# A change to a kernel

A Trainium2 kernel in Tile. Each change is traced through the code before it is run; then its result is given, and at the end why.

## The inputs

From the reference program:

~~~python
kernel_name = 'mk_adj_preln_d4_adj_256_105b7a'
~~~

The reference program's inputs, by name, type and shape:

~~~text
x: float32 [16, 1024, 256]
adj: int32 [1024, 1024]
L0_gnn_W: float32 [256, 256]
L0_gnn_a: float32 [512, 1]
L1_gnn_W: float32 [256, 256]
L1_gnn_a: float32 [512, 1]
L2_gnn_w_qkv: float32 [256, 768]
L2_gnn_ln1_g: float32 [256]
L2_gnn_ln1_b: float32 [256]
L2_gnn_ln2_g: float32 [256]
L2_gnn_ln2_b: float32 [256]
L2_gnn_w1: float32 [256, 256]
L2_gnn_b1: float32 [256]
L2_gnn_w2: float32 [256, 256]
L2_gnn_b2: float32 [256]
L3_gnn_W: float32 [4, 256, 64]
L3_gnn_a: float32 [4, 128]
~~~

## The kernel

This version passes the check below. Parts that the changes do not touch are left out, as marked.

~~~python
import heapq
import itertools
from collections import defaultdict
from contextlib import ExitStack
import concourse.bass as bass
import concourse.tile as tile
from concourse import mybir
from concourse.masks import make_identity
from concourse._compat import with_exitstack
F32 = mybir.dt.float32
BF16 = mybir.dt.bfloat16
U8 = mybir.dt.uint8
I32 = mybir.dt.int32
AF = mybir.ActivationFunctionType
ALU = mybir.AluOpType
AX = mybir.AxisListType
PSUM = bass.MemoryType.PSUM
P = 128
MASKED = -(2.0**100)
START = 3.0e38
EPS = 1e-5
H2 = 8
GAT_HIGH, GAT_LOW = 2.0**45, 2.0**-45
INV_HIGH, INV_LOW = 2.0**80, 2.0**-90
def rows(w):
    return w.rearrange("(k p) f -> p k f", p=P)
def flat(a):
    return a.rearrange("f o -> (f o)")
def one_row(v):
    return v.rearrange("(o f) -> o f", o=1)
def general_path(tc, x, adj, l0_w, l0_a, l1_w, l1_a, w_qkv, ln1_g, ln1_b, ln2_g, ln2_b, w1, b1, w2, b2, l3_w, l3_a, out):
    nc = tc.nc
    B, N, C = x.shape
    NT, KC, HALF = N // P, C // P, 512
    NH, TH = N // HALF, HALF // P
# ... lines 36 to 38 left out
    with ExitStack() as ctx:
        const = ctx.enter_context(tc.tile_pool(name="g_const", bufs=1))
        state = ctx.enter_context(tc.tile_pool(name="g_state", bufs=1))
        work = ctx.enter_context(tc.tile_pool(name="g_work", bufs=2))
        small = ctx.enter_context(tc.tile_pool(name="g_small", bufs=2))
        ps_sc = ctx.enter_context(tc.tile_pool(name="g_ps_sc", bufs=2, space=PSUM))
        ps_tp = ctx.enter_context(tc.tile_pool(name="g_ps_tp", bufs=2, space=PSUM))
        ps_mm = ctx.enter_context(tc.tile_pool(name="g_ps_mm", bufs=2, space=PSUM))
        ident = const.tile([P, P], F32, name="g_ident")
        make_identity(nc, ident)
        minus_half = const.tile([P, NT], F32, name="g_minus_half")
        nc.vector.memset(minus_half, -0.5)
        def spread(v, name):
            t = const.tile([P, v.shape[0]], F32, name=name)
            nc.scalar.dma_start(out=t, in_=one_row(v).to_broadcast([P, v.shape[0]]))
            return t
        def gat_weights(w_heads, a1s, a2s, name):
            heads = len(w_heads)
            hs = C // heads
            wx = const.tile([P, KC, C + heads], F32, name=f"{name}_wx")
            wd = const.tile([P, KC, heads], F32, name=f"{name}_wd")
            for h in range(heads):
                nc.scalar.dma_start(out=wx[:, :, h * hs : (h + 1) * hs], in_=rows(w_heads[h]))
            for h in range(heads):
                for a, to in ((a1s[h], wx[:, :, C + h]), (a2s[h], wd[:, :, h])):
                    ab = work.tile([P, hs], F32, tag="ab", name="g_ab")
                    nc.scalar.dma_start(out=ab, in_=one_row(a).to_broadcast([P, hs]))
                    for k in range(KC):
                        scr = work.tile([P, hs], F32, tag="ab", name="g_scr")
# ... lines 68 to 78 left out
        mask_nz = const.tile([P, NT, N], BF16, name="g_mask_nz")
        mask_pos = const.tile([P, NT, N], BF16, name="g_mask_pos")
        for t in range(NT):
            at = work.tile([P, N], I32, tag="u", name="g_at")
# ... lines 83 to 85 left out
        qkv_sb = const.tile([P, KC, 3 * C], F32, name="g_qkv")
        nc.scalar.dma_start(out=qkv_sb, in_=rows(w_qkv))
        w1_sb = const.tile([P, KC, C], F32, name="g_w1")
        nc.scalar.dma_start(out=w1_sb, in_=rows(w1))
        w2_sb = const.tile([P, KC, C], F32, name="g_w2")
        nc.scalar.dma_start(out=w2_sb, in_=rows(w2))
        b1_sb = const.tile([P, KC, 1], F32, name="g_b1")
        nc.scalar.dma_start(out=b1_sb, in_=b1.rearrange("(k p o) -> p k o", p=P, o=1))
        g1_sb, be1_sb = spread(ln1_g, "g_g1"), spread(ln1_b, "g_be1")
        g2_sb, be2_sb = spread(ln2_g, "g_g2"), spread(ln2_b, "g_be2")
        b2_sb = spread(b2, "g_b2")
        def norm_stats(src):
            stats = small.tile([P, NT, 2], F32, tag="stats", name="g_stats")
            for t in range(NT):
                st = small.tile([P, 6], F32, tag="bn", name="g_st")
                nc.vector.bn_stats(st, src[:, t, :])
                nc.vector.bn_aggr(stats[:, t, :], st)
            r = small.tile([P, NT], F32, tag="rstd", name="g_rstd")
            nc.gpsimd.tensor_scalar(r, stats[:, :, 1], EPS, None, ALU.add)
            nc.gpsimd.tensor_tensor(r, r, minus_half, ALU.pow)
            return stats, r
        def transpose_rows(src, dst, t, func):
            tp = ps_tp.tile([P, KC, P], F32, tag="tp", name="g_tp")
            for k in range(KC):
                nc.tensor.transpose(tp[:, k, :], src[:, k * P : (k + 1) * P], ident)
            nc.scalar.activation(dst[:, :, t * P : (t + 1) * P], tp, func)
        def project(dst, lhsT, rhs):
            for k in range(KC):
                nc.tensor.matmul(dst, lhsT=lhsT[:, k, :], rhs=rhs[:, k, :], start=(k == 0), stop=(k == KC - 1))
        def layer_of(xb, layer):
# ... lines 116 to 123 left out
            hT = state.tile([P, KC, N], F32, tag="hT", name="g_hT")
            y = state.tile([P, NT, C], F32, tag="y", name="g_y")
            for t in range(NT):
                xn = work.tile([P, C], F32, tag="xn", name="g_xn")
# ... lines 128 to 131 left out
            if layer == 2:
                qT = state.tile([P, KC, N], F32, tag="qT", name="g_qT")
                kT = state.tile([P, KC, N], F32, tag="kT", name="g_kT")
                for m in range(2 * KC):
                    for n in range(NH):
                        cols = slice(n * HALF, (n + 1) * HALF)
                        pm = ps_mm.tile([P, HALF], F32, tag="mm", name="g_pm")
                        project(pm, qkv_sb[:, :, m * P : (m + 1) * P], hT[:, :, cols])
                        nc.scalar.copy((qT, kT)[m // KC][:, m % KC, cols], pm)
            v = state.tile([P, NT, C + H3], F32, tag="v", name="g_v")
            for t in range(NT):
                pm = ps_mm.tile([P, HALF], F32, tag="mm", name="g_pm")
                project(pm[:, :width], hT[:, :, t * P : (t + 1) * P], wx)
                nc.scalar.copy(v[:, t, :width], pm[:, :width])
            for h in range(heads):
                if layer != 2:
                    dps = ps_sc.tile([P, N], F32, tag="sc", name="g_dps")
# ... lines 149 to 155 left out
                    dst = work.tile([P, N], F32, tag="dst", name="g_dst")
                    nc.scalar.copy(dst, dps)
                for t in range(NT):
                    u = work.tile([P, N], F32, tag="u", name="g_u")
                    top = small.tile([P, 1], F32, tag="top", name="g_top")
                    neg = small.tile([P, 2], F32, tag="neg", name="g_neg")
                    total = small.tile([P, 1], F32, tag="total", name="g_total")
                    if layer == 2:
                        r0, k = (h * D2) % P, (h * D2) // P
                        sc = ps_sc.tile([P, N], F32, tag="sc", name="g_sc")
# ... lines 166 to 175 left out
                    else:
# ... lines 177 to 180 left out
                        t1 = work.tile([P, N], F32, tag="t1", name="g_t1")
# ... lines 182 to 186 left out
                    pT = work.tile([P, NT, P], F32, tag="pT", name="g_pT")
                    for n in range(NH):
                        tp = ps_tp.tile([P, TH, P], F32, tag="tp", name="g_tpp")
# ... lines 190 to 193 left out
                    av = ps_mm.tile([P, HALF], F32, tag="mm", name="g_av")
                    for j in range(NT):
                        nc.tensor.matmul(av[:, :hs], lhsT=pT[:, j, :], rhs=v[:, j, cols], start=(j == 0), stop=(j == NT - 1))
                    inv = small.tile([P, 1], F32, tag="inv", name="g_inv")
# ... lines 198 to 208 left out
            else:
                for t in range(NT):
                    e = work.tile([P, C], F32, tag="xn", name="g_e")
# ... lines 212 to 215 left out
        def feed_forward(xb, y):
            stats, r = norm_stats(y)
            xT = state.tile([P, KC, N], F32, tag="qT", name="g_xT")
            uT = state.tile([P, KC, N], F32, tag="kT", name="g_uT")
# ... lines 220 to 225 left out
            for m in range(KC):
                for n in range(NH):
                    cols = slice(n * HALF, (n + 1) * HALF)
                    pm = ps_mm.tile([P, HALF], F32, tag="mm", name="g_pm")
                    project(pm, w1_sb[:, :, m * P : (m + 1) * P], xT[:, :, cols])
                    nc.scalar.activation(uT[:, m, cols], pm, AF.Relu, bias=b1_sb[:, m, :])
            for t in range(NT):
                pm = ps_mm.tile([P, HALF], F32, tag="mm", name="g_pm")
# ... lines 234 to 241 left out
        with tc.For_i(0, B, 1) as b:
            xb = state.tile([P, NT, C], F32, tag="x", name="g_x")
            nc.sync.dma_start(out=xb, in_=x[bass.ds(b, 1)].rearrange("o (t p) c -> p (o t) c", p=P))
            for layer in range(4):
                layer_of(xb, layer)
            nc.sync.dma_start(out=out[bass.ds(b, 1)].rearrange("o (t p) c -> p (o t) c", p=P), in_=xb)
def fast_path(tc, bad, x, adj, l0_w, l0_a, l1_w, l1_a, w_qkv, ln1_g, ln1_b, ln2_g, ln2_b, w1, b1, w2, b2, l3_w, l3_a, out):
    nc = tc.nc
    B, N, C = x.shape
    assert B % 2 == 0 and B > 2
    NT, KC, HALF = N // P, C // P, 512
    NH, TH = N // HALF, HALF // P
    D2 = C // H2
    SCALE2 = 1.0 / float(D2) ** 0.5
    H3, _, HS3 = l3_w.shape
    ALPHA = {0: 0.01, 1: 0.2, 3: 0.2}
    HEADS = {0: 1, 1: 1, 2: H2, 3: H3}
    QUAD = P // D2
    ctx = ExitStack()
    with ctx:
        const = ctx.enter_context(tc.tile_pool(name="const", bufs=1))
        state = ctx.enter_context(tc.tile_pool(name="state", bufs=2))
        work = ctx.enter_context(tc.tile_pool(name="work", bufs=2))
        small = ctx.enter_context(tc.tile_pool(name="small", bufs=2))
        ps_sc = ctx.enter_context(tc.tile_pool(name="ps_sc", bufs=2, space=PSUM))
        ps_acc = ctx.enter_context(tc.tile_pool(name="ps_acc", bufs=2, space=PSUM))
        ps_mm = ctx.enter_context(tc.tile_pool(name="ps_mm", bufs=2, space=PSUM))
        ctx.enter_context(tc.manual_schedule())
        xs = {}
        def load_x(b):
            xs[b] = state.tile([P, NT, C], F32, tag="x", name=f"x{b}", bufs=3)
            for n in range(NH):
                ts = slice(n * TH, (n + 1) * TH)
                nc.sync.dma_start(out=xs[b][:, ts, :], in_=x[b, n * HALF : (n + 1) * HALF, :].rearrange("(t p) c -> p t c", p=P))
        load_x(0)
        ident = const.tile([P, P], F32, name="ident")
        make_identity(nc, ident)
        ident_b = const.tile([P, P], BF16, name="ident_b")
        nc.vector.tensor_copy(ident_b, ident)
        minus_half = const.tile([P, 1], F32, name="minus_half")
        nc.vector.memset(minus_half, -0.5)
        def spread(v, name):
            t = const.tile([P, v.shape[0]], F32, name=name)
            nc.sync.dma_start(out=t, in_=one_row(v).to_broadcast([P, v.shape[0]]))
            return t
        def gat_weights(eng, w_heads, a, alpha, name):
            heads = len(w_heads)
            hs = C // heads
            wx = const.tile([P, KC, C + 3 * heads], F32, name=f"{name}_wx")
            for h in range(heads):
                eng.dma_start(out=wx[:, :, h * hs : (h + 1) * hs], in_=rows(w_heads[h]))
            ab = work.tile([P, 2 * C], F32, tag="p", name="ab", bufs=9)
            eng.dma_start(out=ab, in_=one_row(a).to_broadcast([P, 2 * C]))
            def fill(h):
                for half, uses in ((0, ((0, alpha - 1.0),)), (1, ((1, 1.0 - alpha), (2, alpha)))):
                    for part, factor in uses:
                        for k in range(KC):
                            col = C + part * heads + h
                            scr = work.tile([P, HALF], F32, tag="elu", name="scr", bufs=1)
                            nc.vector.scalar_tensor_tensor(
                                scr[:, :hs], wx[:, k, h * hs : (h + 1) * hs], factor,
                                ab[:, (2 * h + half) * hs : (2 * h + half + 1) * hs], ALU.mult, ALU.mult,
                                accum_out=wx[:, k, col : col + 1],
                            )
            return wx, [lambda h=h: fill(h) for h in range(heads)]
        wx0, fill0 = gat_weights(nc.scalar, [l0_w], flat(l0_a), ALPHA[0], "l0")
        edges = [state.tile([P, 2, N], I32, tag="big", name="edges", bufs=4) for _ in range(NT // 2)]
        for t in range(NT):
            nc.sync.dma_start(out=edges[t // 2][:, t % 2, :], in_=adj[t * P : (t + 1) * P, :])
        load_x(1)
        wx1, fill1 = gat_weights(nc.sync, [l1_w], flat(l1_a), ALPHA[1], "l1")
        wx3, fill3 = gat_weights(
            nc.sync, [l3_w[h] for h in range(H3)], l3_a.rearrange("h a -> (h a)"), ALPHA[3], "l3"
        )
        qkv_sb = const.tile([P, KC, 3 * C], F32, name="qkv_sb")
        nc.sync.dma_start(out=qkv_sb, in_=rows(w_qkv))
        load_x(2)
        w1_sb = const.tile([P, KC, C], F32, name="w1_sb")
        nc.sync.dma_start(out=w1_sb, in_=rows(w1))
        w2_sb = const.tile([P, KC, C], F32, name="w2_sb")
        nc.sync.dma_start(out=w2_sb, in_=rows(w2))
        b1_sb = const.tile([P, KC, 1], F32, name="b1_sb")
        nc.sync.dma_start(out=b1_sb, in_=b1.rearrange("(k p o) -> p k o", p=P, o=1))
        g1_sb, be1_sb = spread(ln1_g, "g1_sb"), spread(ln1_b, "be1_sb")
        g2_sb, be2_sb = spread(ln2_g, "g2_sb"), spread(ln2_b, "be2_sb")
        b2_sb = spread(b2, "b2_sb")
        WX = {0: wx0, 1: wx1, 2: qkv_sb[:, :, 2 * C :], 3: wx3}
        mask_nz = const.tile([P, NT, N], U8, name="mask_nz")
        mask_pos = const.tile([P, NT, N], U8, name="mask_pos")
        degree = const.tile([P, 2, NT], F32, name="degree")
        MASKS = ((ALU.not_equal, mask_nz), (ALU.is_gt, mask_pos))
        flags = state.tile([P, NT * C], F32, tag="y", name="flags").bitcast(BF16)
        def mask_of(which, t):
            op, mask = MASKS[which]
            m = flags[:, (t % 4) * N : (t % 4 + 1) * N]
            nc.vector.tensor_scalar(
                m, edges[t // 2][:, t % 2, :], 0.0, 0.0, op, ALU.add, accum_out=degree[:, which, t : t + 1]
            )
            tp = ps_mm.tile([P, NT, P], BF16, tag="mm", name="tp_mask")
            for j in range(NT):
                nc.tensor.transpose(tp[:, j, :], m[:, j * P : (j + 1) * P], ident_b)
            nc.scalar.copy(mask[:, :, t * P : (t + 1) * P], tp)
        gat_seen = const.tile([P, 2, 3 * B], F32, name="gat_seen")
        inv_seen = const.tile([P, 2, B], F32, name="inv_seen")
        stages_t = [const.tile([P, HALF], F32, name=f"turned{i}") for i in range(2)]
        for st in stages_t:
            nc.gpsimd.memset(st, 0.0)
        turned = [0]
        queue = []
        clock = [0.0]
        number = itertools.count()
        def later(delay, fn, pe=0.0, dve=0.0):
            heapq.heappush(queue, (clock[0] + delay, next(number), fn, pe, dve))
        def step():
            due_at, _, fn, pe, dve = heapq.heappop(queue)
            clock[0] = max(clock[0], due_at) + pe
            fn()
            return pe, dve
        def side_work(most_pe, most_dve):
            pe = dve = 0.0
            while queue and queue[0][0] <= clock[0] and pe < most_pe and dve < most_dve:
                more_pe, more_dve = step()
                pe, dve = pe + more_pe, dve + more_dve
        def chain(*steps):
            def link(i):
                delay, fn, pe, dve, free = steps[i]
                def run():
                    if free is not None and not free():
                        later(0.5, run, 0.0, 0.0)
                        return
                    fn()
                    if i + 1 < len(steps):
                        link(i + 1)
                later(delay * haste[0], run, pe, dve)
            link(0)
        haste = [1.0]
        class Ring:
            def __init__(self, bufs, make):
                self.bufs, self.make, self.open = bufs, make, []
            def free(self):
                return len(self.open) < self.bufs or not self.open[-self.bufs][0]
            def take(self):
                assert self.free()
                self.open.append([True])
                return self.make(), self.open[-1]
        rings = {
            "xn": Ring(3, lambda: work.tile([P, C], F32, tag="xn", name="xn", bufs=3)),
            "hT": Ring(4, lambda: state.tile([P, KC, HALF], F32, tag="hT", name="hT", bufs=4)),
        }
        class Stage:
            def __init__(self, layer, b):
                self.layer, self.b, self.ready, self.next = layer, b, False, None
                self.done = 0
                self.heads = HEADS[layer]
                self.hs = C // self.heads
                self.began = False
            def begin(self):
                if self.began:
                    return
                self.began = True
                L = self.layer
                self.hT, self.hT_open = {}, {}
# ... lines 404 to 408 left out
                self.v = state.tile([P, NT, self.heads, self.hs + 1], F32, tag=f"v{place}", name="v", bufs=1)
                if L == 2:
                    self.qT = state.tile([P, KC, N], F32, tag="big", name="qT", bufs=4)
                    self.kT = state.tile([P, KC, N], F32, tag="big", name="kT", bufs=4)
                    self.inv = small.tile([P, NH * 2 * 2, TH, 2], F32, tag="inv2", name="inv2")
                    nc.gpsimd.memset(self.v[:, :, :, self.hs], 1.0)
                else:
                    self.e = small.tile([P, NT, 3 * self.heads], F32, tag="e", name="e", bufs=4)
                if L in (2, 3):
                    self.y = state.tile([P, NT, C], F32, tag="y", name="y")
        def stats_of(src):
            st = small.tile([P, 6], F32, tag="bn", name="st", bufs=3)
            nc.vector.bn_stats(st, src)
            stats = small.tile([P, 2], F32, tag="stats", name="stats", bufs=10)
            nc.vector.bn_aggr(stats, st)
            r = small.tile([P, 1], F32, tag="rstd", name="rstd", bufs=10)
            nc.gpsimd.tensor_scalar(r, stats[:, 1:2], EPS, None, ALU.add)
            nc.gpsimd.tensor_tensor(r, r, minus_half, ALU.pow)
            return stats[:, 0:1], r
        def affine(y, m, r, g, b):
            nc.scalar.activation(y, y, AF.Identity, scale=-1.0, bias=m)
            nc.vector.scalar_tensor_tensor(y, y, r, g, ALU.mult, ALU.mult)
            nc.gpsimd.tensor_tensor(y, b, y, ALU.subtract)
        def transpose_rows(src, dst, t, func, scale=1.0):
            tp = ps_mm.tile([P, KC, P], F32, tag="mm", name="tp")
            for k in range(KC):
                nc.tensor.transpose(tp[:, k, :], src[:, k * P : (k + 1) * P], ident)
            nc.scalar.activation(dst[:, :, t * P : (t + 1) * P], tp, func, scale=scale)
        def project(dst, lhsT, rhs):
            for k in range(KC):
                nc.tensor.matmul(dst, lhsT=lhsT[:, k, :], rhs=rhs[:, k, :], start=(k == 0), stop=(k == KC - 1))
        def way_in(s, t, delay):
            s.begin()
            box = {}
            def stats():
                box["m"], box["r"] = stats_of(xs[s.b][:, t, :])
            def norm():
                xn, box["xn_open"] = rings["xn"].take()
                box["xn"] = xn
                if s.layer in (0, 3):
                    nc.scalar.activation(xn, xs[s.b][:, t, :], AF.Identity, scale=-1.0, bias=box["m"])
                    return
                nc.vector.tensor_scalar(xn, xs[s.b][:, t, :], box["m"], box["r"], ALU.subtract, ALU.mult)
                if s.layer == 2:
                    nc.vector.tensor_scalar(s.y[:, t, :], xn, 0.0, None, ALU.max)
            n, i = t // TH, t % TH
            def turn():
                if i == 0:
                    s.hT[n], s.hT_open[n] = rings["hT"].take()
                transpose_rows(box["xn"], s.hT[n], i, AF.Relu, -1.0 if s.layer in (0, 3) else 1.0)
                box["xn_open"][0] = False
            def values():
                w = WX[s.layer]
                width = w.shape[2]
                pm = ps_mm.tile([P, HALF], F32, tag="mm", name="pm")
                project(pm[:, :width], s.hT[n][:, :, i * P : (i + 1) * P], w)
                heads = pm[:, :C].rearrange("p (h d) -> p h d", h=s.heads)
                if s.layer == 2:
                    nc.scalar.copy(s.v[:, t, :, : s.hs], heads)
                    return
                scale = s.e[:, t, 2 * s.heads :]
                if s.layer in (0, 3):
                    nc.scalar.activation(s.e[:, t, :], pm[:, C:width], AF.Exp, scale=box["r"])
                    both = small.tile([P, s.heads], F32, tag="both", name="both", bufs=3)
                    nc.vector.tensor_scalar(both, scale, box["r"], None, ALU.mult)
                    scale = both
                else:
                    nc.scalar.activation(s.e[:, t, :], pm[:, C:width], AF.Exp)
                if s.heads == 1:
                    nc.scalar.activation(s.v[:, t, 0, :C], pm[:, :C], AF.Identity, scale=scale)
                else:
                    nc.vector.tensor_tensor(
                        s.v[:, t, :, : s.hs], heads, scale.unsqueeze(2).to_broadcast([P, s.heads, s.hs]), ALU.mult
                    )
            def last():
                values()
                s.done += 1
                if s.layer == 2 and i == TH - 1:
                    for m in range(2 * KC):
                        later(0.5 * m, lambda m=m: queries_keys(s, m, n), 1.7)
                elif i == TH - 1:
                    s.hT_open[n][0] = False
                    if s.done == NT:
                        later(1.0, lambda: see_gat(s))
            chain(
                (delay, stats, 0.0, 0.6, None),
                (3.0, norm, 0.0, (0.0, 0.4, 0.7, 0.0)[s.layer], rings["xn"].free),
                (4.0, turn, 0.2, 0.0, rings["hT"].free if i == 0 else lambda: n in s.hT),
                (3.0, last, 0.9, 0.4 if s.layer == 3 else 0.0, lambda: s.done == t),
            )
        def queries_keys(s, m, n):
            cols = slice(n * HALF, (n + 1) * HALF)
            pm = ps_mm.tile([P, HALF], F32, tag="mm", name="pm")
            project(pm, qkv_sb[:, :, m * P : (m + 1) * P], s.hT[n])
            dst = (s.qT, s.kT)[m // KC][:, m % KC, cols]
            nc.scalar.copy(dst, pm)
            if m == 2 * KC - 1:
                s.hT_open[n][0] = False
                s.ready = n == NH - 1
        def see_gat(s):
            H = s.heads
            s.ready = True
            i = {0: 0, 1: B, 3: 2 * B}[s.layer] + s.b
            if H == 1:
                nc.gpsimd.tensor_copy(s.v[:, :, :, s.hs], s.e[:, :, 2 * H :])
            nc.vector.tensor_reduce(gat_seen[:, 0, i : i + 1], s.e, AX.XY, ALU.add)
            nc.vector.tensor_reduce(gat_seen[:, 1, i : i + 1], s.e[:, :, H : 2 * H], AX.XY, ALU.min)
        def gat_front(s, n, h, box):
            H = s.heads
            mask = mask_nz if s.layer == 0 else mask_pos
            cols = slice(n * HALF, (n + 1) * HALF)
            def spread_source():
                rp = ps_sc.tile([P, HALF], F32, tag="sc", name="rp")
                for i in range(TH):
                    nc.tensor.matmul(
                        rp[:, i * P : (i + 1) * P], lhsT=s.e[:, n * TH + i, h : h + 1].to_broadcast([P, P]),
                        rhs=ident, start=True, stop=True,
                    )
                box["r"] = work.tile([P, HALF], F32, tag="r", name="r", bufs=2)
                nc.scalar.copy(box["r"], rp)
            def weights(j):
                if j % 2 == 0:
                    box[j // 2] = work.tile([P, 2, HALF], F32, tag="p", name="p", bufs=9)
                nc.vector.scalar_tensor_tensor(
                    box[j // 2][:, j % 2, :], box["r"], s.e[:, j, H + h : H + h + 1], mask[:, j, cols], ALU.max, ALU.mult
                )
            return [spread_source] + [lambda j=j: weights(j) for j in range(NT)]
        def gat_back(s, n, h, box):
            def group(i, part, parts):
                if part == 0:
                    box["av"] = ps_acc.tile([P, HALF], F32, tag="acc", name="av")
                av = box["av"]
                each = NT // parts
                for j in range(part * each, (part + 1) * each):
                    nc.tensor.matmul(
                        av[:, : s.hs + 1], lhsT=box[j // 2][:, j % 2, i * P : (i + 1) * P], rhs=s.v[:, j, h, :],
                        start=(j == 0), stop=(j == NT - 1),
                    )
                if part == parts - 1:
                    gat_out(s, n * TH + i, h, av)
            parts = 2 if s.heads == 1 else 1
            return [lambda i=i, q=q: group(i, q, parts) for i in range(TH) for q in range(parts)]
        def gat_out(s, t, h, av):
            hs = s.hs
            inv = small.tile([P, 1], F32, tag="inv", name="inv", bufs=4)
            nc.vector.reciprocal(inv, av[:, hs : hs + 1])
            xt = xs[s.b][:, t, :]
            if s.layer == 0:
                o = work.tile([P, C], F32, tag="o", name="o", bufs=2)
                nc.scalar.activation(o, av[:, :C], AF.Relu, scale=inv)
                later(1.0, lambda: nc.gpsimd.tensor_add(xt, xt, o))
                way_in(s.next, t, 3.0)
            elif s.layer == 1:
                ex = work.tile([P, C], F32, tag="o", name="ex", bufs=2)
                o = work.tile([P, C], F32, tag="o", name="o", bufs=2)
                nc.scalar.activation(ex, av[:, :C], AF.Exp, scale=inv)
                nc.scalar.activation(o, av[:, :C], AF.Relu, scale=inv)
                def add():
                    nc.vector.scalar_tensor_tensor(xt, ex, 1.0, xt, ALU.min, ALU.add)
                    nc.vector.scalar_tensor_tensor(xt, o, -1.0, xt, ALU.add, ALU.add)
                later(1.5, add, 0.0, 0.9)
                way_in(s.next, t, 3.0)
        def pair_sources(s, hp, hh):
            h = 2 * hp + hh
            rp = ps_sc.tile([P, N], F32, tag="sc", name="rp2")
            for i in range(NT):
                nc.tensor.matmul(
                    rp[:, i * P : (i + 1) * P], lhsT=s.e[:, i, h : h + 1].to_broadcast([P, P]), rhs=ident,
                    start=True, stop=True,
                )
            if hh == 0:
                s.r[hp] = state.tile([P, 2, N], F32, tag="big", name="r2", bufs=4)
            nc.scalar.copy(s.r[hp][:, hh, :], rp)
        def pair_front(s, hp, j, box):
            H = s.heads
            def weights():
                for hh in range(2):
                    col = H + 2 * hp + hh
                    p = s.p[hp, j, hh] = work.tile([P, N], F32, tag="p", name="p2", bufs=9)
                    nc.vector.scalar_tensor_tensor(
                        p, s.r[hp][:, hh, :], s.e[:, j, col : col + 1], mask_pos[:, j, :], ALU.max, ALU.mult
                    )
            return [weights]
        def pair_back(s, hp, j, box):
            H, hs = s.heads, s.hs
            W = P // (2 * NH)
            def both(matmul):
                for jj in (j // 2 * 2, j // 2 * 2 + 1):
                    for n in range(NH):
                        for hh in range(2):
                            matmul(jj, n, hh, 2 * hp + hh, s.p[hp, jj, hh][:, n * HALF : (n + 1) * HALF])
            def values():
                if j == 0:
                    s.acc = [ps_acc.tile([P, HALF], F32, tag="acc", name="acc2") for _ in range(NH)]
                both(lambda jj, n, hh, h, p: nc.tensor.matmul(
                    s.acc[n][hh * hs : (hh + 1) * hs, :], lhsT=s.v[:, jj, h, :hs], rhs=p,
                    start=(jj == 0), stop=(jj == NT - 1),
                ))
                if j == NT - 2:
                    for n in range(NH):
                        nc.scalar.copy(quarters(s)[:, n, :], s.acc[n])
            def totals():
                if j == 1:
                    s.sums = ps_sc.tile([P, 2, HALF], F32, tag="sc", name="sums")
                both(lambda jj, n, hh, h, p: nc.tensor.matmul(
                    s.sums[(2 * n + hh) * W : (2 * n + hh + 1) * W, 0, :],
                    lhsT=s.e[:, jj, 2 * H + h : 2 * H + h + 1].to_broadcast([P, W]), rhs=p,
                    start=(jj == 0), stop=(jj == NT - 1),
                ))
                if j == NT - 1:
                    pair_out(s, hp)
            return [totals if j % 2 else values]
        def quarters(s):
            return s.y.rearrange("p t c -> p (t c)").rearrange("p (f q) -> p f q", f=2 * NH)
        def pair_out(s, hp):
            hs = s.hs
            W = P // (2 * NH)
            y4 = quarters(s)
            sums = work.tile([P, HALF], F32, tag="elu", name="sums_sb", bufs=1)
            nc.scalar.copy(sums, s.sums[:, 0, :])
            inv = small.tile([P, TH, NH, 2], F32, tag="inv3", name="inv3")
            def turn_sums():
                tp = ps_mm.tile([P, TH, P], F32, tag="mm", name="tps")
                for i in range(TH):
                    nc.tensor.transpose(tp[:, i, :], sums[:, i * P : (i + 1) * P], ident)
                ends = tp.rearrange("p t (g w) -> p t g w", w=W)[:, :, :, 0]
                nc.vector.reciprocal(inv.rearrange("p t n h -> p t (n h)"), ends)
            later(2.0, turn_sums, 0.4, 0.2)
            for n in range(NH):
                ts = slice(n * TH, (n + 1) * TH)
                xo = xs[s.b][:, ts, 2 * hp * hs : 2 * (hp + 1) * hs]
                y3 = y4[:, NH + n, :].rearrange("p (t c) -> p t c", t=TH)
                ex = y4[:, n, :].rearrange("p (t c) -> p t c", t=TH)
                def turn(n=n, y3=y3, xo=xo):
                    tp = ps_mm.tile([P, TH, P], F32, tag="mm", name="tpv")
                    for i in range(TH):
                        nc.tensor.transpose(tp[:, i, :], y4[:, n, i * P : (i + 1) * P], ident)
                    nc.vector.tensor_tensor(
                        y3.rearrange("p t (h d) -> p t h d", h=2), tp.rearrange("p t (h d) -> p t h d", h=2),
                        inv[:, :, n, :].unsqueeze(3).to_broadcast([P, TH, 2, hs]), ALU.mult,
                    )
                    nc.gpsimd.tensor_scalar(xo, xo, -1.0, None, ALU.add)
                def power(ex=ex, y3=y3):
                    nc.scalar.activation(ex, y3, AF.Exp)
                def leave(n=n, ts=ts, ex=ex, y3=y3, xo=xo):
                    nc.vector.scalar_tensor_tensor(xo, y3, 0.0, xo, ALU.max, ALU.add)
                    nc.vector.scalar_tensor_tensor(xo, ex, 1.0, xo, ALU.min, ALU.add)
                    if hp == s.heads // 2 - 1:
                        for t0 in range(n * TH, (n + 1) * TH, TH // 2):
                            nc.sync.dma_start(
                                out=out[s.b, t0 * P : (t0 + TH // 2) * P, :].rearrange("(t p) c -> p t c", p=P),
                                in_=xs[s.b][:, t0 : t0 + TH // 2, :],
                            )
                        if n == NH - 1 and s.b + 3 < B:
                            load_x(s.b + 3)
                chain((3.0 + 1.5 * n, turn, 0.4, 0.7, None), (3.0, power, 0.0, 0.0, None), (3.0, leave, 0.0, 1.4, None))
        def dot_front(s, n, g, j, box):
            def scores():
                cols = slice(n * HALF, (n + 1) * HALF)
                scs = []
                for pair in range(QUAD // 2):
                    sc = ps_sc.tile([P, 2, HALF], F32, tag="sc", name="sc")
                    scs.append(sc)
                    for hh in range(2):
                        r0 = (2 * pair + hh) * D2
                        nc.tensor.matmul(
                            sc[:, hh, :], lhsT=s.kT[r0 : r0 + D2, g, j * P : (j + 1) * P],
                            rhs=s.qT[r0 : r0 + D2, g, cols], start=True, stop=True,
                        )
                for pair, sc in enumerate(scs):
                    p = box[pair] = work.tile([P, 2, HALF], F32, tag="p", name="pe", bufs=9)
                    nc.scalar.activation(p, sc, AF.Exp, scale=SCALE2)
            def masked():
                m = mask_pos[:, j, n * HALF : (n + 1) * HALF].unsqueeze(1).to_broadcast([P, 2, HALF])
                for pair in range(QUAD // 2):
                    nc.vector.tensor_tensor(box[pair], box[pair], m, ALU.mult)
            return [scores, masked]
        def dot_back(s, n, g, j, box):
            def values():
                for pair in range(QUAD // 2):
                    if j == 0:
                        s.acc[pair] = ps_acc.tile([P, HALF], F32, tag="acc", name="acc")
# ... lines 691 to 700 left out
        def dot_out(s, n, g, pair, acc):
# ... lines 702 to 709 left out
            def turn():
                tp = ps_mm.tile([P, TH, P], F32, tag="mm", name="tpo")
                for i in range(TH):
                    nc.tensor.transpose(tp[:, i, :used], st[:used, i * P : (i + 1) * P], ident[:used, :used])
                halves = tp.rearrange("p t (hh d) -> p t hh d", hh=2)
                nc.vector.reciprocal(inv, halves[:, :, :, D2])
                z = work.tile([P, TH, 2, D2], F32, tag="z", name="z", bufs=2)
                nc.vector.tensor_tensor(
                    z, halves[:, :, :, :D2], inv.unsqueeze(3).to_broadcast([P, TH, 2, D2]), ALU.mult
                )
                yt = s.y[:, ts, c0 : c0 + 2 * D2]
                nc.gpsimd.tensor_add(yt, yt, z.rearrange("p t hh d -> p t (hh d)"))
            def see():
                nc.vector.tensor_reduce(inv_seen[:, 0, s.b : s.b + 1], s.inv, AX.XYZ, ALU.add)
                nc.vector.tensor_reduce(inv_seen[:, 1, s.b : s.b + 1], s.inv, AX.XYZ, ALU.min)
            def last():
                turn()
                s.turned += 1
                if s.turned % (KC * QUAD // 2) == 0:
                    feed_forward(s, n)
                    if n == NH - 1:
                        later(1.0, see, 0.0, 0.5)
            later(3.0, last, 0.4, 0.7)
        def feed_forward(s, n):
            T_of = {"turned": 0}
            for i in range(TH):
                t = n * TH + i
                yt = s.y[:, t, :]
                box = {}
                def stats(yt=yt, box=box):
                    box["m"], box["r"] = stats_of(yt)
                def norm(yt=yt, box=box):
                    affine(yt, box["m"], box["r"], g1_sb, be1_sb)
                def turn(yt=yt, i=i):
                    if i == 0:
                        T_of["x"], T_of["x_open"] = rings["hT"].take()
                    transpose_rows(yt, T_of["x"], i, AF.Copy)
                    nc.gpsimd.tensor_add(yt, yt, b2_sb)
                def turned(turn=turn):
                    turn()
                    T_of["turned"] += 1
                    if T_of["turned"] == TH:
                        chain((2.5, lambda: first(0), 1.7, 0.0, rings["hT"].free), (0.5, lambda: first(1), 1.7, 0.0, None))
                chain(
                    (2.0, stats, 0.0, 0.6, None), (3.0, norm, 0.0, 0.5, None),
                    (4.0, turned, 0.2, 0.0, rings["hT"].free if i == 0 else lambda: "x" in T_of),
                )
            def first(m):
                pm = ps_mm.tile([P, HALF], F32, tag="mm", name="pm")
                project(pm, w1_sb[:, :, m * P : (m + 1) * P], T_of["x"])
                if m == 0:
                    T_of["u"], T_of["u_open"] = rings["hT"].take()
                nc.scalar.activation(T_of["u"][:, m, :], pm, AF.Relu, bias=b1_sb[:, m, :])
                if m == KC - 1:
                    T_of["x_open"][0] = False
                    for i in range(TH):
                        finish(n * TH + i, i)
            def finish(t, i):
                box = {}
                def second():
                    yt = s.y[:, t, :]
                    pm = ps_mm.tile([P, HALF], F32, tag="mm", name="pm")
                    project(pm[:, :C], T_of["u"][:, :, i * P : (i + 1) * P], w2_sb)
                    nc.vector.tensor_add(yt, yt, pm[:, :C])
                    box["m"], box["r"] = stats_of(yt)
                    T_of["used"] = T_of.get("used", 0) + 1
                    if T_of["used"] == TH:
                        T_of["u_open"][0] = False
                def norm():
                    yt, xt = s.y[:, t, :], xs[s.b][:, t, :]
                    affine(yt, box["m"], box["r"], g2_sb, be2_sb)
                    nc.gpsimd.tensor_add(xt, xt, yt)
                    way_in(s.next, t, 3.0)
                chain((2.5, second, 0.9, 1.0, None), (3.0, norm, 0.0, 0.5, None))
        by_key = {(layer, b): Stage(layer, b) for layer in range(4) for b in range(B)}
        for (layer, b), s in by_key.items():
            s.next = by_key.get((layer + 1, b))
            s.acc, s.r, s.p, s.turned, s.left = {}, {}, {}, 0, 0
        def keys_of(s):
            if s.layer == 2:
                return [(n, g, j) for n in range(NH) for g in range(KC) for j in range(NT)]
            if s.layer == 3:
                return [(hp, j) for hp in range(s.heads // 2) for j in range(NT)]
            return [(n, h) for n in range(NH) for h in range(s.heads)]
        order = [(0, 0), (0, 1), (1, 0), (1, 1)]
        for b in range(0, B, 2):
            order += [(2, b), (2, b + 1), (3, b), (0, b + 2), (3, b + 1), (0, b + 3), (1, b + 2), (1, b + 3)]
        sequence = [(by_key[key], k) for key in order if key in by_key for k in keys_of(by_key[key])]
        PARTS = {2: (dot_front, dot_back), 3: (pair_front, pair_back)}
        items = []
        for s, key in sequence:
            box = {}
            front, back = PARTS.get(s.layer, (gat_front, gat_back))
            items.append((s, key, front(s, *key, box), back(s, *key, box)))
        slots = [(i, fn) for i, (_, _, _, back) in enumerate(items) for fn in back]
        first_slot = {}
        for at_slot, (i, _) in enumerate(slots):
            first_slot.setdefault(i, at_slot)
        due, after = defaultdict(list), defaultdict(list)
        early = []
        for i, (s, key, front, _) in enumerate(items):
            first = first_slot[i]
            if s.layer == 2:
                due[first - 2].append((s, front[0]))
                after[first - 2].append((s, front[1]))
            elif s.layer == 3:
                hp, j = key
                if j == 0:
                    for hh in range(2):
                        due[first - 5 + 2 * hh].append((s, lambda s=s, hp=hp, hh=hh: pair_sources(s, hp, hh)))
                after[first - 3].append((s, front[0]))
            else:
                before = items[i - 1][0] if i else s
                lead = 0 if before.next is s else 3 if before.layer == 3 else 8
                for f, piece in enumerate(front):
                    slot = first - lead + f * lead // len(front)
                    (early if slot < 0 else due[slot]).append((s, piece))
        def settle(s):
            while not s.ready:
                assert queue
                step()
        for t in range(NT):
            way_in(by_key[0, 0], t, 1.0 * t)
        for piece in fill0:
            piece()
        settle(by_key[0, 0])
        for t in range(TH):
            mask_of(0, t)
        for s, piece in early:
            piece()
        for t in range(TH, NT):
            mask_of(0, t)
        for i, piece in enumerate(fill1 + fill3):
            later(0.5 + 1.5 * i, piece, 0.6, 1.3)
        for t in range(NT):
            later(20.0 + 3.0 * t, lambda t=t: mask_of(1, t), 0.6, 1.3)
        opens = {}
        for (s, _, _, _), (after_it, _, _, _) in zip(items, items[1:]):
            if s is not after_it and after_it.layer == 0:
                opens[s] = after_it
        for at_slot, (i, fn) in enumerate(slots):
            s = items[i][0]
            if s in opens:
# ... lines 853 to 855 left out
            haste[0] = 0.6 if s.layer < 2 else 1.0
            for fs, piece in due[at_slot]:
                settle(fs)
                piece()
            fn()
            for fs, piece in after[at_slot]:
                settle(fs)
                piece()
            clock[0] += {2: 3.0, 3: 2.8}.get(s.layer, 1.75)
            if s.layer == 2:
# ... lines 866 to 874 left out
                  (degree.rearrange("p w t -> p (w t)"), 1.0, ALU.is_ge))
        ok = const.tile([P, len(checks)], F32, name="ok")
        for i, (seen, bound, op) in enumerate(checks):
            held = small.tile([P, 3 * B], F32, tag="held", name="held")[:, : seen.shape[1]]
            nc.vector.tensor_scalar(held, seen, bound, None, op)
            nc.vector.tensor_reduce(ok[:, i : i + 1], held, AX.X, ALU.min)
        broken = const.tile([P, 2], F32, name="broken")
        nc.vector.tensor_reduce(broken[:, 0:1], ok, AX.X, ALU.min)
        nc.vector.tensor_scalar(broken[:, 0:1], broken[:, 0:1], -1.0, 1.0, ALU.mult, ALU.add)
        nc.vector.memset(broken[:, 1:2], 1.0)
        count = ps_mm.tile([P, HALF], F32, tag="mm", name="count")
        nc.tensor.matmul(count[:1, :1], lhsT=broken[:, 0:1], rhs=broken[:, 1:2], start=True, stop=True)
        nc.vector.tensor_copy(bad, count[:1, :1])
@with_exitstack
def kernel_body(ctx: ExitStack, tc: tile.TileContext, *args):
    nc = tc.nc
    flag = ctx.enter_context(tc.tile_pool(name="flag", bufs=1))
    bad = flag.tile([1, 1], I32, name="bad")
    fast_path(tc, bad, *args)
    found = nc.values_load(bad[0:1, 0:1], min_val=0, max_val=P)
    with tc.If(found > 0):
        general_path(tc, *args)
_INS = [
# ... lines 898 to 901 left out
def kernel(**inputs):
# ... lines 903 to 909 left out
    for name in _INS:
        a = _np.ascontiguousarray(inputs[name])
        arrays[f"in_{name}_dram"] = a
        args.append(nc.dram_tensor(f"in_{name}_dram", a.shape, _mybir.dt.from_np(a.dtype), kind="ExternalInput").ap())
    shape = inputs["x"].shape
    args.append(nc.dram_tensor("out_0_dram", shape, _mybir.dt.from_np(_np.dtype("float32")), kind="ExternalOutput").ap())
# ... lines 916 to 920 left out
~~~

## The check

Each version is built for the chip and then run in the instruction-level simulator with its race detector on. The run must end, and the outputs must be finite and agree with the reference within bounds. A version can fail by a data race, a semaphore race, a deadlock, NaN or inf, wrong values, a read of memory that it has not written, or a refusal by the build. The simulator fills memory that was never written with NaN and refuses most reads of bytes that still belong to an earlier tile. Tile gives a tile its slot at its first write; tiles of one tag take their slots in the order in which the code first writes them, while other ready work may be reordered; a deadlock over slots is found when the kernel is built.

## Change 1, to the kernel above

~~~diff
--- before.py
+++ after.py
@@ -263,6 +263,7 @@
         state = ctx.enter_context(tc.tile_pool(name="state", bufs=2))
         work = ctx.enter_context(tc.tile_pool(name="work", bufs=2))
         small = ctx.enter_context(tc.tile_pool(name="small", bufs=2))
+        dram = ctx.enter_context(tc.tile_pool(name="dram", bufs=2, space=bass.MemoryType.DRAM))
         ps_sc = ctx.enter_context(tc.tile_pool(name="ps_sc", bufs=2, space=PSUM))
         ps_acc = ctx.enter_context(tc.tile_pool(name="ps_acc", bufs=2, space=PSUM))
         ps_mm = ctx.enter_context(tc.tile_pool(name="ps_mm", bufs=2, space=PSUM))
@@ -324,7 +325,20 @@
         nc.sync.dma_start(out=b1_sb, in_=b1.rearrange("(k p o) -> p k o", p=P, o=1))
         g1_sb, be1_sb = spread(ln1_g, "g1_sb"), spread(ln1_b, "be1_sb")
         g2_sb, be2_sb = spread(ln2_g, "g2_sb"), spread(ln2_b, "be2_sb")
-        b2_sb = spread(b2, "b2_sb")
+        b2_row = work.tile([P, HALF], F32, tag="elu", name="b2_row", bufs=1)
+        nc.sync.dma_start(out=b2_row[:, :C], in_=one_row(b2).to_broadcast([P, C]))
+        b2_col = const.tile([P, KC, 1], F32, name="b2_col")
+        nc.sync.dma_start(out=b2_col, in_=b2.rearrange("(k p o) -> p k o", p=P, o=1))
+        def fold_bias():
+            nc.vector.tensor_add(be1_sb, be1_sb, b2_row[:, :C])
+            for m in range(KC):
+                pm = ps_mm.tile([P, HALF], F32, tag="mm", name="pm_b")
+                for k in range(KC):
+                    nc.tensor.matmul(
+                        pm[:, :1], lhsT=w1_sb[:, k, m * P : (m + 1) * P], rhs=b2_col[:, k, :],
+                        start=(k == 0), stop=(k == KC - 1),
+                    )
+                nc.vector.tensor_tensor(b1_sb[:, m, :], b1_sb[:, m, :], pm[:, :1], ALU.subtract)
         WX = {0: wx0, 1: wx1, 2: qkv_sb[:, :, 2 * C :], 3: wx3}
         mask_nz = const.tile([P, NT, N], U8, name="mask_nz")
         mask_pos = const.tile([P, NT, N], U8, name="mask_pos")
@@ -419,16 +433,15 @@
         def stats_of(src):
             st = small.tile([P, 6], F32, tag="bn", name="st", bufs=3)
             nc.vector.bn_stats(st, src)
-            stats = small.tile([P, 2], F32, tag="stats", name="stats", bufs=10)
+            stats = small.tile([P, 2], F32, tag="stats", name="stats", bufs=8)
             nc.vector.bn_aggr(stats, st)
-            r = small.tile([P, 1], F32, tag="rstd", name="rstd", bufs=10)
+            r = small.tile([P, 1], F32, tag="rstd", name="rstd", bufs=8)
             nc.gpsimd.tensor_scalar(r, stats[:, 1:2], EPS, None, ALU.add)
             nc.gpsimd.tensor_tensor(r, r, minus_half, ALU.pow)
             return stats[:, 0:1], r
         def affine(y, m, r, g, b):
-            nc.scalar.activation(y, y, AF.Identity, scale=-1.0, bias=m)
-            nc.vector.scalar_tensor_tensor(y, y, r, g, ALU.mult, ALU.mult)
-            nc.gpsimd.tensor_tensor(y, b, y, ALU.subtract)
+            nc.vector.scalar_tensor_tensor(y, y, m, g, ALU.subtract, ALU.mult)
+            nc.vector.scalar_tensor_tensor(y, y, r, b, ALU.mult, ALU.add)
         def transpose_rows(src, dst, t, func, scale=1.0):
             tp = ps_mm.tile([P, KC, P], F32, tag="mm", name="tp")
             for k in range(KC):
@@ -508,6 +521,8 @@
         def see_gat(s):
             H = s.heads
             s.ready = True
+            if s.layer == 3:
+                pair_sources(s)
             i = {0: 0, 1: B, 3: 2 * B}[s.layer] + s.b
             if H == 1:
                 nc.gpsimd.tensor_copy(s.v[:, :, :, s.hs], s.e[:, :, 2 * H :])
@@ -568,17 +583,21 @@
                     nc.vector.scalar_tensor_tensor(xt, o, -1.0, xt, ALU.add, ALU.add)
                 later(1.5, add, 0.0, 0.9)
                 way_in(s.next, t, 3.0)
-        def pair_sources(s, hp, hh):
-            h = 2 * hp + hh
-            rp = ps_sc.tile([P, N], F32, tag="sc", name="rp2")
-            for i in range(NT):
-                nc.tensor.matmul(
-                    rp[:, i * P : (i + 1) * P], lhsT=s.e[:, i, h : h + 1].to_broadcast([P, P]), rhs=ident,
-                    start=True, stop=True,
-                )
-            if hh == 0:
+        def pair_sources(s):
+            H = s.heads
+            tp = ps_mm.tile([P, HALF], F32, tag="mm", name="tpr")
+            turned = tp[: NT * 3 * H, :P]
+            nc.tensor.transpose(turned, s.e.rearrange("p t c -> p (t c)"), ident)
+            rows_sb = small.tile([NT * 3 * H, P], F32, tag="rows", name="rows_sb", bufs=1)
+            nc.vector.tensor_copy(rows_sb, turned)
+            kept = dram.tile([H, NT, P], F32, tag="kept", name="kept")
+            for t in range(NT):
+                nc.sync.dma_start(out=kept[:, t, :], in_=rows_sb[3 * t * H : 3 * t * H + H, :])
+            for hp in range(H // 2):
                 s.r[hp] = state.tile([P, 2, N], F32, tag="big", name="r2", bufs=4)
-            nc.scalar.copy(s.r[hp][:, hh, :], rp)
+                for hh in range(2):
+                    row = kept[2 * hp + hh].rearrange("t q -> (t q)").rearrange("(o f) -> o f", o=1)
+                    nc.sync.dma_start(out=s.r[hp][:, hh, :], in_=row.to_broadcast([P, N]))
         def pair_front(s, hp, j, box):
             H = s.heads
             def weights():
@@ -647,12 +666,12 @@
                         y3.rearrange("p t (h d) -> p t h d", h=2), tp.rearrange("p t (h d) -> p t h d", h=2),
                         inv[:, :, n, :].unsqueeze(3).to_broadcast([P, TH, 2, hs]), ALU.mult,
                     )
-                    nc.gpsimd.tensor_scalar(xo, xo, -1.0, None, ALU.add)
                 def power(ex=ex, y3=y3):
                     nc.scalar.activation(ex, y3, AF.Exp)
+                    nc.scalar.activation(ex, ex, AF.Relu, scale=-1.0, bias=1.0)
                 def leave(n=n, ts=ts, ex=ex, y3=y3, xo=xo):
                     nc.vector.scalar_tensor_tensor(xo, y3, 0.0, xo, ALU.max, ALU.add)
-                    nc.vector.scalar_tensor_tensor(xo, ex, 1.0, xo, ALU.min, ALU.add)
+                    nc.vector.tensor_tensor(xo, xo, ex, ALU.subtract)
                     if hp == s.heads // 2 - 1:
                         for t0 in range(n * TH, (n + 1) * TH, TH // 2):
                             nc.sync.dma_start(
@@ -744,14 +763,13 @@
                     if i == 0:
                         T_of["x"], T_of["x_open"] = rings["hT"].take()
                     transpose_rows(yt, T_of["x"], i, AF.Copy)
-                    nc.gpsimd.tensor_add(yt, yt, b2_sb)
                 def turned(turn=turn):
                     turn()
                     T_of["turned"] += 1
                     if T_of["turned"] == TH:
                         chain((2.5, lambda: first(0), 1.7, 0.0, rings["hT"].free), (0.5, lambda: first(1), 1.7, 0.0, None))
                 chain(
-                    (2.0, stats, 0.0, 0.6, None), (3.0, norm, 0.0, 0.5, None),
+                    (2.0, stats, 0.0, 0.6, None), (3.0, norm, 0.0, 1.0, None),
                     (4.0, turned, 0.2, 0.0, rings["hT"].free if i == 0 else lambda: "x" in T_of),
                 )
             def first(m):
@@ -780,7 +798,7 @@
                     affine(yt, box["m"], box["r"], g2_sb, be2_sb)
                     nc.gpsimd.tensor_add(xt, xt, yt)
                     way_in(s.next, t, 3.0)
-                chain((2.5, second, 0.9, 1.0, None), (3.0, norm, 0.0, 0.5, None))
+                chain((2.5, second, 0.9, 1.0, None), (3.0, norm, 0.0, 1.0, None))
         by_key = {(layer, b): Stage(layer, b) for layer in range(4) for b in range(B)}
         for (layer, b), s in by_key.items():
             s.next = by_key.get((layer + 1, b))
@@ -814,9 +832,8 @@
                 after[first - 2].append((s, front[1]))
             elif s.layer == 3:
                 hp, j = key
-                if j == 0:
-                    for hh in range(2):
-                        due[first - 5 + 2 * hh].append((s, lambda s=s, hp=hp, hh=hh: pair_sources(s, hp, hh)))
+                if key == (0, 0):
+                    due[first - 6].append((s, lambda: None))
                 after[first - 3].append((s, front[0]))
             else:
                 before = items[i - 1][0] if i else s
@@ -839,7 +856,7 @@
             piece()
         for t in range(TH, NT):
             mask_of(0, t)
-        for i, piece in enumerate(fill1 + fill3):
+        for i, piece in enumerate(fill1 + [fold_bias] + fill3):
             later(0.5 + 1.5 * i, piece, 0.6, 1.3)
         for t in range(NT):
             later(20.0 + 3.0 * t, lambda t=t: mask_of(1, t), 0.6, 1.3)
@@ -875,7 +892,7 @@
                   (degree.rearrange("p w t -> p (w t)"), 1.0, ALU.is_ge))
         ok = const.tile([P, len(checks)], F32, name="ok")
         for i, (seen, bound, op) in enumerate(checks):
-            held = small.tile([P, 3 * B], F32, tag="held", name="held")[:, : seen.shape[1]]
+            held = small.tile([P, 3 * B], F32, tag="held", name="held", bufs=1)[:, : seen.shape[1]]
             nc.vector.tensor_scalar(held, seen, bound, None, op)
             nc.vector.tensor_reduce(ok[:, i : i + 1], held, AX.X, ALU.min)
         broken = const.tile([P, 2], F32, name="broken")
~~~

### Trace

1. The hunks in order, with sizes inferred from the printed shapes. `mask_of` puts `[P, NT, P]` BF16 in an mm tile, and `quarters` splits `NT*C` into 4 parts of HALF. These fit N=1024, NT=8, C=256, KC=2, NH=2, TH=4; `pair_back` then wants hs=64, so H3=4.
   - A DRAM pool `dram` with bufs=2.
   - `b2_sb` is replaced by `b2_row` (pool work, tag "elu", bufs=1) and `b2_col` (const). `fold_bias` changes `be1_sb` and `b1_sb` and uses mm PSUM tiles.
   - `stats` and `rstd` go from 10 to 8 bufs.
   - `affine` becomes two Vector instructions.
   - `see_gat` calls `pair_sources(s)` for layer 3.
   - `pair_sources` becomes one transpose, a `rows_sb` copy, 8 stores to `kept` and 4 broadcast loads to two "big" tiles.
   - The ELU's minus one moves from GpSimd to a Scalar Relu plus a Vector subtract.
   - The `b2_sb` add is removed and delay costs are altered.
   - The due entry becomes an empty lambda at `first - 6`.
   - `fold_bias` is queued between `fill1` and `fill3`, and `held` gets bufs=1.

2. PSUM: sc has 2 tiles of 4 KiB (4 banks), acc has 2 banks and mm has 2, so 8 in all. `tpr` and `pm_b` reuse tag mm, with no growth.

3. `fold_bias` arithmetic. Is the result unchanged when b2 is added before the first linear? `be1 + b2` makes y' = y + b2. The product with w1 then carries an extra w1ᵀb2. The matmul forms it with `lhsT=w1_sb[:, k, m*P:(m+1)*P]` and `rhs=b2_col[:, k, :]` over k=0,1, and the result is subtracted from `b1_sb[:, m, :]`. The residual keeps b2 once. The values agree. The subtract reads one PSUM input and one SBUF input, which is within the PSUM page's limit.

4. `affine`: (y-m)*g, then *r + b. The old form was b - ((m-y)*r*g). They are equal.

5. `pair_sources`: `s.e` flattens to 8*12 = 96 columns, and the transpose gives 96 rows by 128. Row 12t+c holds column c of tile t. The slice `rows_sb[3*t*H : 3*t*H + H]` is 0:4 for t=0, 48:52 for t=4 and 84:88 for t=7, which are heads 0 to 3. `kept[h]` flattened as (t q) is source node order, matching `rp[:, i*P:(i+1)*P]` before. All 8 stores cover `kept` before the four loads, and Tile tracks the DRAM tile, so the loads wait for completion.

6. Who holds the "big" slots when two r2 tiles are taken at once? `see_gat` for (3,b) is queued only at `s.done == NT`. That needs every output tile of (2,b), so every score matmul of (2,b) is already emitted. Its qT and kT slots can be released while (2,b+1) keeps its two. For (3,b+1) the pair of (2,b+1) is finished in the same way. No cycle there.

7. The empty lambda at `first - 6` still passes through `settle(fs)`, which drains until `s.ready`. `see_gat` sets that and fills `s.r` in the same call. `weights` comes at `first - 3`. `s.r` exists by then.

8. ELU: xo + max(y,0) - relu(1 - exp(y)) equals xo + max(y,0) + min(exp(y),1) - 1. `power` writes `ex` twice on Scalar, and `leave` reads it afterwards. Tile orders the overlapping accesses.

9. Tag "elu" now has one slot and three users: `b2_row`, `scr` in `fill`, and `sums_sb`. Which is written first? `nc.sync.dma_start(out=b2_row[:, :C], ...)` runs in the setup text. `gat_weights` only returns lambdas; `fill0` is called later, in `for piece in fill0: piece()`. So `b2_row` takes the only slot first.

10. When is `b2_row` released? Its only reader is `nc.vector.tensor_add(be1_sb, be1_sb, b2_row[:, :C])` in `fold_bias`. That is placed by `for i, piece in enumerate(fill1 + [fold_bias] + fill3): later(...)`, after `fill0`, `settle(by_key[0, 0])`, the masks and the early pieces. `fill1` has one head, so `fold_bias` is i=1, due 2.0 after the clock at that point.

11. First trip of `fill0`: h=0, half=0, part=0, k=0. `scr` needs the "elu" slot and is written by `nc.vector.scalar_tensor_tensor(scr[:, :hs], ...)`. The slot is held by `b2_row` until the add has read it. The add is a later Vector instruction in the same stream. Six such fills for l0 (3 parts × 2 k) and six for l1 come before the add.

12. Could the add be moved ahead? It depends only on two DMA loads, so a free scheduler might pick it while `scr` waits. This body, however, runs under `ctx.enter_context(tc.manual_schedule())`. The whole queue/clock machinery, with `Ring.free` refusing a take while an old tile is open, orders instructions by hand. Under that kept order, Vector is stopped at the first `scr` write, and the add that would free the slot stands behind it. That is a closed cycle: scr write → release of `b2_row` → add → Vector order → scr write.

13. Did the passing code have the same pattern? There, `scr` and `sums_sb` share the slot, but each `scr` ends with its own instruction. `sums_sb` is read by `turn_sums`, which comes after all fills. The long-lived `ab` tiles sit in tag "p" with 9 slots and take only 3. So the passing code never keeps "elu" open across another user's first write in this way.

14. `stats`/`rstd` at 8: the eight `way_in` chains of one stage can hold 8 `r` tiles until `last`. Exactly 8 fit for (0,0). With other stages interleaved more could be open, but the lines at 853 that place them are left out, so this stays a possibility only.

15. Space: `b2_sb` goes (1024 bytes), `rows_sb` adds 512 and `b2_col` 8. Growth is not positive before padding, and `b2_row` is no bigger than `scr`.

16. Weighing: the arithmetic, the DRAM round trip and the "big" slots close. The single "elu" slot does not, since its holder's only reader follows two fills that need the slot on the same Vector stream. It is met at the first fill, before any output. The remaining doubt is whether the schedule mode could hoist the add. The forecast is a slot deadlock found when the kernel is built.

Verdict before the run: it deadlocks (chance of passing: 17 in 100).

### Result

The version deadlocked.

~~~text
DeadlockException: Deadlock detected!
Tile scr_161 (needed by I-162, InstTensorScalarPtr from kernel.py::302) is waiting for a slot of tag 'elu' of pool 'work' (bufs=1); all of that tag's slots are held by b2_row_145.
If the tiles on a line above must be live at the same time, raise bufs= for their tag or give some of them another tag.
  line 933, in kernel: with _tile.TileContext(nc) as tc:
~~~

## Trying a fix

Steps 9 to 12 hold: `b2_row_145` keeps the only `elu` slot, and `scr_161`, needed by I-162, precedes its sole reader in `fold_bias`. One cure is to put the reader before the fills; issuing the add in the setup adds no buffer.

~~~diff
--- before.py
+++ after.py
@@ -330,6 +330,6 @@
         b2_col = const.tile([P, KC, 1], F32, name="b2_col")
         nc.sync.dma_start(out=b2_col, in_=b2.rearrange("(k p o) -> p k o", p=P, o=1))
+        nc.vector.tensor_add(be1_sb, be1_sb, b2_row[:, :C])
         def fold_bias():
-            nc.vector.tensor_add(be1_sb, be1_sb, b2_row[:, :C])
             for m in range(KC):
                 pm = ps_mm.tile([P, HALF], F32, tag="mm", name="pm_b")
~~~

The add needs only the loads of `be1_sb` and `b2_row`, neither of which waits for a fill, so the slot is free for the first `scr`. The arithmetic and the space total stay as they were. The matrix part of `fold_bias` stays queued. What may still be hidden is a slot shortage in `stats` and `rstd` at 8, or a fault in the DRAM round trip; both look less likely than a pass. Chance of passing: 79 in 100.

The patched version passed the check.

The pass confirms that the early add frees the slot for the fills; the patched version was not run on a chip. The patch cures the fault for the check at no cost in buffers. It adds an order: the first fill now stands behind the add, and so behind the loads of `be1_sb` and `b2_row`.

## Why change 1 failed

A tag has `bufs` slots, and a tile holds its slot until its last access. That rule comes from the message and the code. It ends in a deadlock where the last access of every holder can only come after the write that needs the slot, as it does here in the hand-made order. Before the change b2 sat in `const` through `spread(b2, "b2_sb")`. The tag "elu" then held only `scr` and `sums_sb`: each `scr` was done with its own instruction, and `sums_sb` was first written after the fills, so no tile held the slot across the first fills.

On a chip. The build stops while the instructions are being ordered, so no program exists and nothing reaches a chip.

The trace in hindsight. Steps 9 to 12 decided it and hold: the single slot, the first writer, the late reader and the Vector order. Step 12 took the meaning of `manual_schedule()` from its name, and both runs agree with that reading.

The doubt in step 14 about 8 `stats` and `rstd` slots rested partly on left-out lines. The patched version keeps both at `bufs=8` and passes, so no deadlock arises there. It also keeps the `kept` round trip and the two "big" tiles of steps 5 and 6.

To carry over. When a setup tile is moved into a tag that already has users, list that tag's first writes in code order and find the new tile's last access. Where the issue order on an engine is kept, and the next tile's first write and the holders' last accesses are all on that engine, at least one holder of the tag's `bufs` slots must have its last access ahead of the next tile's first write; with `bufs=1` that holder is the tile before it.
